# A change to a kernel

A Trainium2 kernel in Tile. Each change is traced through the code before it is run; then its result is given, and at the end why.

## The inputs

From the reference program:

~~~python
kernel_name = 'mk_adaln_ffn_d2_seqx_r4_058f0b'
~~~

The reference program's inputs, by name, type and shape:

~~~text
x: float32 [32, 64, 1024]
itok_B_0_7: int32 [32]
itok_B_78_3631: int32 [32]
L0_cond_W: float32 [1024, 1024]
L0_cond_Wr: float32 [8, 1024]
L0_cond_A: float32 [8, 16, 1024]
L0_cond_B: float32 [8, 1024, 16]
L0_ffn_Wq: float32 [64, 1024]
L0_ffn_Wr: float32 [48, 64]
L0_ffn_aux_keys: float32 [256, 64]
L0_ffn_aux_values: float32 [256, 1024]
L0_ffn_Wvd: float32 [64, 1024]
L0_ffn_Wvu: float32 [1024, 64]
L0_ffn_Wu1: float32 [256, 1024]
L0_ffn_bu1: float32 [256]
L0_ffn_Wu2: float32 [1, 256]
L0_ffn_bu2: float32 [1]
L0_ffn_gate_w1: float32 []
L0_ffn_gate_bias: float32 []
L0_ffn_log_rel: float32 [256]
L1_cond_log_dt: float32 [64]
L1_cond_C: float32 [64, 64, 2]
L1_cond_log_A_real: float32 [64, 64]
L1_cond_A_imag: float32 [64, 64]
L1_cond_D: float32 [64]
L1_ffn_c1_w: float32 [16, 1024]
L1_ffn_c2_w: float32 [3584, 16]
L1_ffn_w1: float32 [3584, 1024]
L1_ffn_w2t: float32 [3584, 1024]
~~~

## The kernel

This version passes the check below.

~~~python
import dataclasses
import math
from contextlib import ExitStack
import numpy as np
import concourse.bass as bass
import concourse.tile as tile
from concourse import mybir
from concourse.bass import ds
from concourse._compat import with_exitstack
from concourse.masks import make_identity
F32 = mybir.dt.float32
F32R = mybir.dt.float32r
BF16 = mybir.dt.bfloat16
F16 = mybir.dt.float16
I32 = mybir.dt.int32
AF = mybir.ActivationFunctionType
ALU = mybir.AluOpType
AX = mybir.AxisListType
PE = mybir.EngineType.PE
PSUM = bass.MemoryType.PSUM
DRAM = bass.MemoryType.DRAM
P = 128
KT = 8
NCH = 4
CT = 512
NH = 64
NB = 32
KZ = 1152
KOFF = 127
RG = 4
NG = 7
BIG = 1.0e30
MARK = -3.0e38
MAGIC = 12582912.0
TWO_PI = 6.283185
INV2PI = 1.0 / (2.0 * math.pi)
def _bits12(v):
    m, e = math.frexp(v)
    return math.ldexp(round(m * 4096.0) / 4096.0, e)
C_H = _bits12(INV2PI)
C_M = _bits12(INV2PI - C_H)
C_L = INV2PI - C_H - C_M
LN2_H = 0.693359375
LN2_L = math.log(2.0) - LN2_H
@with_exitstack
def _program(ctx: ExitStack, tc: tile.TileContext, a: dict, out: bass.AP):
    nc = tc.nc
    V, S, G, T, D = nc.vector, nc.scalar, nc.gpsimd, nc.tensor, nc.sync
    def f(ap):
        return ap.bitcast(F32)
    const = ctx.enter_context(tc.tile_pool(name="const", bufs=1))
    ps = ctx.enter_context(tc.tile_pool(name="ps", bufs=2, space=PSUM))
    dram = ctx.enter_context(tc.tile_pool(name="dram", bufs=1, space=DRAM))
    def psum(tag, name, bufs=2):
        return ps.tile([P, CT], F32, tag=tag, name=name, bufs=bufs)
    def split(src, hi, lo, lo_eng):
        S.copy(hi, src)
        lo_eng.tensor_tensor(out=lo, in0=src, in1=f(hi), op=ALU.subtract)
    XC = dram.tile([NCH, P, 8, KT, NH], F32, name="XC")
    Y = dram.tile([NCH, KT, P, CT], F32, name="Y")
    KZS = dram.tile([NH, 2, KZ], F16, name="KZS")
    WTS = dram.tile([KT, P, 2, KT * P], F32, name="WTS")
    WVS = dram.tile([P, 2, KT * P], F32, name="WVS")
    W1S = dram.tile([28, P, 2, KT * P], F16, name="W1S")
    W2S = dram.tile([NG, KT, P, 2, RG * P], F16, name="W2S")
    C2S = dram.tile([NG, P, CT], F32, name="C2S")
    sh = ctx.enter_context(tc.tile_pool(name="sh", bufs=2))
    ident = const.tile([P, P], F32, name="ident")
    make_identity(nc, ident)
    identr = const.tile([P, P], F32R, name="identr")
    V.tensor_copy(identr, ident)
    lmask = const.tile([P, KT, NB], F32, name="lmask")
    perm = const.tile([1, NB], I32, name="perm")
    kc = const.tile([1, NCH], I32, name="kc")
    wn = const.tile([P, 57], F32, name="wn")
    xn = const.tile([P, 32], F32, name="xn")
    yn = const.tile([P, 16], F32, name="yn")
    up = const.tile([P, 8], F32, name="up")
    dn = const.tile([P, 8], F32, name="dn")
    fac = const.tile([P, NH], F32, name="fac")
    low = const.tile([P, 16, 64], F32, name="low")
    ga = const.tile([P, 16], F32, name="ga")
    zs = const.tile([P, 16], F32, name="zs")
    iK = const.tile([P, NH], F32, name="iK")
    ones = const.tile([P, P], F32, name="ones")
    V.memset(ones, 1.0)
    expo = const.tile([P, NH], I32, name="expo")
    G.iota(expo, pattern=[[0, NH]], base=0x7F800000, channel_multiplier=0)
    keep = const.tile([P, CT], BF16, name="keep")
    V.memset(keep, 1.0)
    V.memset(keep.rearrange("p (n s) -> p n s", s=64)[:, :, 0:1], 0.0)
    def t2k(tag, name, dt=F32, bufs=2):
        return sh.tile([P, CT], dt, tag=tag, name=name, bufs=bufs)
    def t1k(tag, name, bufs=2):
        return sh.tile([P, 256], F32, tag=tag, name=name, bufs=bufs)
    def ts(o, i, s1_, op0, s2_=None, op1=None):
        if op1 is None:
            V.tensor_scalar(out=o, in0=i, scalar1=s1_, scalar2=None, op0=op0)
        else:
            V.tensor_scalar(out=o, in0=i, scalar1=s1_, scalar2=s2_, op0=op0, op1=op1)
    def tt(o, x, y, op):
        V.tensor_tensor(out=o, in0=x, in1=y, op=op)
    def stt(o, x, s, y, op0, op1):
        V.scalar_tensor_tensor(out=o, in0=x, scalar=s, in1=y, op0=op0, op1=op1)
    def pow2(up, down, bound, n):
        ts(down, bound, 1.0e-30, ALU.max)
        e = down.bitcast(I32)
        tt(e, e, expo[:, :n], ALU.bitwise_and)
        ts(up.bitcast(I32), e, -1.0, ALU.mult, float((254 + 14) << 23), ALU.add)
        ts(e, e, float(14 << 23), ALU.subtract)
    def pmax(m, n, name):
        pt = psum("m", name)
        T.transpose(pt[0:n, 0:P], m, ident)
        mm = sh.tile([8, 1], F32, tag="mm", name="mm" + name)
        V.tensor_reduce(out=mm[0:n], in_=pt[0:n, 0:P], axis=AX.X, op=ALU.max)
        dg = sh.tile([8, 8], F32, tag="dg", name="dg" + name)
        ts(dg[0:n, 0:n], ident[0:n, 0:n], mm[0:n], ALU.mult)
        T.matmul(pt[:, P : P + n], ones[0:n, :], dg[0:n, 0:n], start=True, stop=True, skip_group_check=True)
        return pt[:, P : P + n]
    def root(o, i):
        S.activation(o, i, AF.Sqrt)
        ts(o, o, 1.02, ALU.mult)
    def w_stage(pool, shape, src, scr, tag, name, bufs, eng):
        st_ = pool.tile([P, 1088], F32, tag="stg", name="s" + name)
        n = math.prod(shape[2:])
        D.dma_start(st_[:, :n], src)
        w = pool.tile(shape, F32R, tag=tag, name=name, bufs=bufs)
        split(st_[:, :n], w[:, 0], w[:, 1], eng)
        if scr is not None:
            G.dma_start(scr, f(w))
        return w
    pa_ctx = ExitStack()
    ac = pa_ctx.enter_context(tc.tile_pool(name="ac", bufs=1))
    kp = pa_ctx.enter_context(tc.tile_pool(name="kp", bufs=1))
    aw = pa_ctx.enter_context(tc.tile_pool(name="aw", bufs=2))
    def load(pool, shape, src, name, tag=None, dt=F32, bufs=None):
        t = pool.tile(shape, dt, tag=tag or name, name=name, bufs=bufs)
        D.dma_start(t, src)
        return t
    def stage(shape, src, name):
        t = aw.tile([P, 1088], F32, tag="stg", name=name)
        n = math.prod(shape[1:])
        v = t[: shape[0], :n]
        if len(shape) == 3:
            v = v.rearrange("p (a b) -> p a b", b=shape[2])
        D.dma_start(v, src)
        return v
    awr = ac.tile([P, KT, 272], F32R, name="awr")
    uqh = ac.tile([P, KT, 322], F32R, name="uqh")
    uql = ac.tile([P, KT, 320], F32R, name="uql")
    bth = ac.tile([P, 1024], F32R, name="bth")
    btl = ac.tile([P, 1024], F32R, name="btl")
    xk = {}
    wk = {}
    lenc = load(ac, [NB, 1], a["lenc"], "lenc", dt=I32)
    lens = load(ac, [NB, NB], a["lens"], "lens", dt=I32)
    langs = load(ac, [NB, 1], a["langs"], "langs", dt=I32)
    sf = ac.tile([NB, 4], F32, name="sf")
    lcol, gcol, bcol, rank = (sf[:, i : i + 1] for i in range(4))
    V.tensor_copy(lcol, lenc)
    V.tensor_copy(gcol, langs)
    si = ac.tile([NB, NB + 1], I32, name="si")
    G.iota(si[:, 0:NB], pattern=[[1, NB]], base=0, channel_multiplier=0)
    G.iota(si[:, NB : NB + 1], pattern=[[0, 1]], base=0, channel_multiplier=1)
    V.tensor_copy(bcol, si[:, NB : NB + 1])
    io = ac.tile([NB, NB], F32, name="io")
    V.tensor_copy(io, si[:, 0:NB])
    lrow = ac.tile([NB, NB], F32, name="lrow")
    V.tensor_copy(lrow, lens)
    so = ac.tile([NB, NB], F32, name="so")
    ts(so, lrow, lcol, ALU.is_equal)
    stt(so, io, bcol, so, ALU.is_lt, ALU.mult)
    stt(so, lrow, lcol, so, ALU.is_gt, ALU.add)
    V.tensor_reduce(out=rank, in_=so, axis=AX.X, op=ALU.add)
    slot = ac.tile([NB, NB], F32, name="slot")
    ts(slot, io, rank, ALU.is_equal)
    psl = psum("m", "psl")
    sw = ac.tile([NB, 2, P], F32, name="sw")
    V.tensor_copy(sw[:, 0, :], bcol.to_broadcast([NB, P]))
    V.tensor_copy(sw[:, 1, :], lcol.to_broadcast([NB, P]))
    T.matmul(psl[:, 0:NB], sw[:, 0, :], slot, start=True, stop=True)
    T.matmul(psl[:, NB : 2 * NB], sw[:, 1, :], slot, start=True, stop=True, skip_group_check=True)
    V.tensor_copy(perm, psl[0:1, 0:NB])
    lensf = ac.tile([P, NB], F32, name="lensf")
    V.tensor_copy(lensf, psl[:, NB : 2 * NB])
    li = ac.tile([P, KT], I32, name="li")
    G.iota(li, pattern=[[P, KT]], base=0, channel_multiplier=0)
    lf = ac.tile([P, KT], F32, name="lf")
    V.tensor_copy(lf, li)
    kq_ = ac.tile([1, NCH, KT], F32, name="kq_")
    tt(kq_, lensf[0:1, 0:NB:8].unsqueeze(2).to_broadcast([1, NCH, KT]), lf[0:1, :].unsqueeze(1).to_broadcast([1, NCH, KT]), ALU.is_gt)
    kf = ac.tile([1, NCH], F32, name="kf")
    V.tensor_reduce(out=kf, in_=kq_, axis=AX.X, op=ALU.add)
    ts(kf, kf, -1.0, ALU.add, 0.0, ALU.max)
    V.tensor_copy(kc, kf)
    ei = ac.tile([NB, 8], F32, name="ei")
    ts(ei, io[:, 0:8], gcol, ALU.is_equal, 5.0, ALU.mult)
    lbias = ac.tile([P, 16, 8], F32, name="lbias")
    def prep_lang(c):
        pl = psum("m", f"plang{c}")
        for t in range(4):
            e = aw.tile([NB, 2, NH], F32, tag="le", name=f"le{c}_{t}")
            s0 = c * 8 + t * 2
            V.tensor_copy(e, slot[:, s0 : s0 + 2].unsqueeze(2).to_broadcast([NB, 2, NH]))
            T.matmul(pl[:, t * 8 : t * 8 + 8], e.rearrange("b s h -> b (s h)"), ei, start=True, stop=True, skip_group_check=True)
        V.tensor_copy(lbias[:, c * 4 : c * 4 + 4, :], pl[:, 0:32].rearrange("p (t e) -> p t e", e=8))
    def load_x(c, q):
        h = aw.tile([P, 2, CT], F32R, tag="xh", name=f"xh{c}_{q}", bufs=5)
        l = aw.tile([P, 2, CT], F32R, tag="xl", name=f"xl{c}_{q}", bufs=5)
        for s in range(0, 8, 2):
            t = t2k("xr", f"xs{c}_{q}_{s}", bufs=3).rearrange("p (s k h) -> p s k h", s=4, k=2)[:, 0:2]
            for j in range(2):
                D.dma_start(t[:, j], a["xb"][ds(bslot[c * 8 + s + j], 1), :, 2 * q : 2 * q + 2].rearrange("o p k h -> (o p) k h"))
            hs = slice(s * NH, (s + 2) * NH)
            split(t.rearrange("p s k h -> p k s h"), h[:, :, hs].rearrange("p k (s h) -> p k s h", h=NH), l[:, :, hs].rearrange("p k (s h) -> p k s h", h=NH), V)
        for k in range(2):
            xk[c, q * 2 + k] = (h[:, k, :], l[:, k, :])
    bslot = {}
    def load_slots(c):
        for s in range(8):
            bslot[c * 8 + s] = nc.sync.value_load(perm[0:1, c * 8 + s : c * 8 + s + 1], min_val=0, max_val=NB - 1)
    def load_w(c, o):
        if c == 0:
            wk[c, o] = w_stage(aw, [P, 2, KT * P], a["WT"][o], WTS[o], "wt", f"wt{c}_{o}", 2, V)
        else:
            wk[c, o] = aw.tile([P, 2, KT * P], F32R, tag="wt", name=f"wt{c}_{o}", bufs=2)
            D.dma_start(f(wk[c, o]), WTS[o])
    st = stage([P, KT, 136], a["AWr"], "awrs")
    split(st, awr[:, :, 0:136], awr[:, :, 136:272], V)
    load_slots(0)
    for q in range(4):
        load_x(0, q)
    load_w(0, 0)
    st = stage([P, 1024], a["Bt"], "bts")
    split(st, bth, btl, G)
    def prep_uq():
        V.tensor_copy(uqh[:, :, 320:322], ones[:, 0:16].rearrange("p (k t) -> p k t", t=2))
        for k0, k1 in ((0, 3), (3, 6), (6, 8)):
            st = stage([P, k1 - k0, 320], a["U1Q"][:, k0:k1, :], f"uqs{k0}")
            split(st, uqh[:, k0:k1, 0:320], uql[:, k0:k1, :], G)
    lrel = load(ac, [P, 256], a["lrel"], "lrel")
    bu1 = load(ac, [P, 256], a["bu1"], "bu1")
    wu2 = load(ac, [P, 256], a["Wu2"], "wu2")
    sc = load(ac, [P, 3], a["sc"], "sc")
    mkh = ac.tile([P, CT], F32R, name="mkh")
    mkl = ac.tile([P, CT], F32R, name="mkl")
    vvm = ac.tile([P, 2, 256], F32R, name="vvm")
    s1 = ac.tile([P, 16], F32, name="s1")
    s2 = ac.tile([P, 16], F32, name="s2")
    le = ac.tile([P, 16], F32, name="le")
    def prep_mask():
        lj = ac.tile([P, KT], I32, name="lj")
        G.iota(lj, pattern=[[P, KT]], base=0, channel_multiplier=1)
        lg_ = ac.tile([P, KT], F32, name="lg_")
        V.tensor_copy(lg_, lj)
        for i in range(KT):
            ts(lmask[:, i, :], lensf, lg_[:, i : i + 1], ALU.is_gt)
    def prep_memory():
        kw = stage([P, 432], a["kw"], "kw")
        keysT, wr2T, wr2d = kw[:, 0:256], kw[0:64, 256:304], kw[0:48, 304:432]
        mkt = aw.tile([P, 1088], F32, tag="stg", name="mkt")
        mkf, rkT = mkt[:, 0:CT], mkt[0:48, CT : CT + 256]
        pr = psum("m", "prk")
        T.matmul(pr[:48, :256], wr2T, keysT[:64, :], start=True, stop=True)
        S.copy(rkT, pr[:48, :256])
        pm = psum("m", "pmk")
        T.matmul(pm[:, :256], wr2d, rkT, start=True, stop=True)
        ts(mkf[:, :256], pm[:, :256], 1.0 / math.sqrt(48.0), ALU.mult)
        ts(mkf[:, 256:], keysT, 0.125, ALU.mult)
        split(mkf, mkh, mkl, V)
        pv = psum("m", "pvv")
        for k0, k1 in ((0, 3), (3, 6), (6, 8)):
            st = stage([P, k1 - k0, 320], a["avw"][:, k0:k1, :], f"avs{k0}")
            for k in range(k0, k1):
                for s in range(2):
                    T.matmul(pv[:, s * 256 : s * 256 + 64], st[:, k - k0, s * P : (s + 1) * P], st[:, k - k0, 256:320], start=k == 0 and s == 0, stop=k == KT - 1 and s == 1, skip_group_check=True)
        for s in range(2):
            src = pv[:, s * 256 : s * 256 + 64]
            S.copy(vvm[:, s, 0:64], src)
            tt(vvm[:, s, 64:128], src, f(vvm[:, s, 0:64]), ALU.subtract)
        V.tensor_copy(vvm[:, :, 128:256], f(vvm[:, :, 0:128]))
    def prep_pred():
        st = stage([P, KT * P], a["c1rep"], "c1s")
        V.tensor_reduce(out=wn[:, 56:57], in_=st, axis=AX.X, op=ALU.max, apply_absolute_value=True)
        for j in range(0, NG, 2):
            n = min(2, NG - j)
            st = stage([P, n, CT], a["c2st"][:, j : j + n, :], f"c2s{j}")
            for i in range(n):
                ct = t2k("xr", f"c2r{j + i}", F32R, 3)
                S.copy(ct, st[:, i])
                G.tensor_tensor(out=ct[64:128, :], in0=st[64:128, i], in1=f(ct[64:128, :]), op=ALU.subtract)
                D.dma_start(C2S[j + i], f(ct))
    def norms(j):
        st = stage([P, 1024], a["w1n"][j] if j < 28 else a["w2n"][j - 28], f"wn{j}")
        jk = aw.tile([P, 1024], BF16, tag="sq", name=f"junk{j}")
        S.activation(jk, st, AF.Square, accum_out=wn[:, j : j + 1])
    def w_scales():
        m3 = aw.tile([P, 3], F32, name="m3", bufs=1)
        for i in range(2):
            V.tensor_reduce(out=m3[:, i : i + 1], in_=wn[:, i * 28 : i * 28 + 28], axis=AX.X, op=ALU.max)
        V.tensor_copy(m3[:, 2:3], wn[:, 56:57])
        pm = pmax(m3, 3, "pwn")
        b3 = aw.tile([P, 3], F32, name="b3", bufs=1)
        root(b3[:, 0:2], pm[:, 0:2])
        V.tensor_copy(b3[:, 2:3], pm[:, 2:3])
        pow2(up[:, 0:3], dn[:, 0:3], b3, 3)
    _knum = [0]
    def kt(shape, tag, dt=F32, bufs=1):
        _knum[0] += 1
        return kp.tile(shape, dt, tag=tag, name=f"{tag}_{_knum[0]}", bufs=bufs)
    def rnd(o, i):
        ts(o, i, MAGIC, ALU.add)
        ts(o, o, MAGIC, ALU.subtract)
    def expm1_parts(x, n):
        q, r, p_ = (kt([P, 2 * NH], f"e_{i}")[:, :n] for i in "qrp")
        si = kt([P, 2 * NH], "e_i", I32)[:, :n]
        em = kt([P, 2 * NH], "e_em")[:, :n]
        ex = kt([P, 2 * NH], "e_ex", bufs=2)[:, :n]
        ts(q, x, -87.0, ALU.max, 88.0, ALU.min)
        ts(r, q, 1.0 / math.log(2.0), ALU.mult)
        rnd(p_, r)
        stt(r, p_, -LN2_H, q, ALU.mult, ALU.add)
        stt(r, p_, -LN2_L, r, ALU.mult, ALU.add)
        ts(q, p_, 127.0, ALU.add, 8388608.0, ALU.mult)
        V.tensor_copy(si, q)
        s = si.bitcast(F32)
        cs = [1.0 / math.factorial(i) for i in range(1, 10)]
        ts(p_, r, cs[8], ALU.mult, cs[7], ALU.add)
        for i in range(6, -1, -1):
            tt(p_, p_, r, ALU.mult)
            ts(p_, p_, cs[i], ALU.add)
        tt(p_, p_, r, ALU.mult)
        tt(p_, p_, s, ALU.mult)
        ts(q, s, -1.0, ALU.add)
        tt(em, p_, q, ALU.add)
        tt(ex, p_, s, ALU.add)
        return em, ex
    def wrap(o, i):
        r = kt(list(i.shape), f"wr{i.shape[-1]}_{len(i.shape)}")
        rnd(r, i)
        tt(o, i, r, ALU.subtract)
    dre = fh = fl = al_ = be_ = offs = qf = pf = kd = dpd = None
    def prep_k():
        nonlocal dre, fh, fl, al_, be_, offs, qf, pf, kd, dpd
        half = slice(0, 64), slice(64, 128)
        ldt = load(kp, [P, NH], a["ldt"], "ldt")
        lar = load(kp, [P, NH], a["lAr"], "lar")
        aim = load(kp, [P, NH], a["Aim"], "aim")
        c0t = load(kp, [P, NH], a["C0"], "c0t")
        c1t = load(kp, [P, NH], a["C1"], "c1t")
        dpd = load(kp, [P, 16], a["Dp"], "dpd")
        lg = kt([P, 2 * NH], "lg")
        V.tensor_copy(lg[:, :NH], ldt)
        V.tensor_copy(lg[:, NH:], lar)
        _, ex = expm1_parts(lg, 2 * NH)
        dt = kt([P, NH], "dt")
        V.tensor_copy(dt, ex[:, :NH])
        are = kt([P, NH], "are")
        ts(are, ex[:, NH:], -1.0, ALU.mult)
        dre = kt([P, NH], "dre")
        tt(dre, are, dt, ALU.mult)
        dim_ = kt([P, NH], "dim")
        tt(dim_, aim, dt, ALU.mult)
        em, ex = expm1_parts(dre, NH)
        ah = kt([P, NH], "ah", F32R)
        V.tensor_copy(ah, dim_)
        al = kt([P, NH], "al")
        tt(al, dim_, f(ah), ALU.subtract)
        fh = kt([P, NH], "fh")
        fl = kt([P, NH], "fl")
        t0 = kt([P, NH], "t0")
        t1 = kt([P, NH], "t1")
        ts(t0, f(ah), C_H, ALU.mult)
        rnd(t1, t0)
        tt(t0, t0, t1, ALU.subtract)
        ts(t1, t0, 4096.0, ALU.mult)
        rnd(t1, t1)
        ts(fh, t1, 1.0 / 4096.0, ALU.mult)
        tt(fl, t0, fh, ALU.subtract)
        ts(t0, al, C_H, ALU.mult)
        rnd(t1, t0)
        tt(t0, t0, t1, ALU.subtract)
        ts(t1, f(ah), C_M, ALU.mult)
        tt(t0, t0, t1, ALU.add)
        ts(t1, f(ah), C_L, ALU.mult)
        stt(t1, al, C_M, t1, ALU.mult, ALU.add)
        tt(t0, t0, t1, ALU.add)
        tt(fl, fl, t0, ALU.add)
        th = kt([P, NH], "th")
        tt(th, fh, fl, ALU.add)
        wrap(th, th)
        sn = kt([P, NH], "sn")
        S.activation(sn, th, AF.Sin, scale=TWO_PI)
        sh = kt([P, NH], "sh")
        S.activation(sh, th, AF.Sin, scale=TWO_PI / 2)
        nr = kt([P, NH], "nr")
        ni = kt([P, NH], "ni")
        tt(sh, sh, sh, ALU.mult)
        ts(t0, sh, -2.0, ALU.mult, 1.0, ALU.add)
        tt(nr, em, t0, ALU.mult)
        stt(nr, sh, -2.0, nr, ALU.mult, ALU.add)
        tt(ni, ex, sn, ALU.mult)
        br = kt([P, NH], "br")
        bi = kt([P, NH], "bi")
        tt(t0, nr, are, ALU.mult)
        tt(t1, ni, aim, ALU.mult)
        tt(br, t0, t1, ALU.add)
        tt(t0, ni, are, ALU.mult)
        tt(t1, nr, aim, ALU.mult)
        tt(bi, t0, t1, ALU.subtract)
        tt(t0, are, are, ALU.mult)
        tt(t1, aim, aim, ALU.mult)
        tt(t0, t0, t1, ALU.add)
        V.reciprocal(t0, t0)
        ts(t0, t0, 2.0, ALU.mult)
        tt(br, br, t0, ALU.mult)
        tt(bi, bi, t0, ALU.mult)
        ctr = kt([P, NH], "ctr")
        cti = kt([P, NH], "cti")
        tt(t0, br, c0t, ALU.mult)
        tt(t1, bi, c1t, ALU.mult)
        tt(ctr, t0, t1, ALU.subtract)
        tt(t0, br, c1t, ALU.mult)
        tt(t1, bi, c0t, ALU.mult)
        tt(cti, t0, t1, ALU.add)
        stt(t0, ctr, -1.0, ctr, ALU.mult, ALU.max)
        stt(t1, cti, -1.0, cti, ALU.mult, ALU.max)
        tt(t0, t0, t1, ALU.add)
        pb_ = psum("m", "pbound")
        T.matmul(pb_[:, :NH], ones, t0, start=True, stop=True)
        drep = load(kp, [P, NH], a["Drep"], "drep")
        stt(t1, drep, -1.0, drep, ALU.mult, ALU.max)
        tt(t1, t1, pb_[:, :NH], ALU.add)
        sK = kt([P, NH], "sK")
        pow2(sK, iK, t1, NH)
        for j in range(4):
            js = slice(j * 32, (j + 1) * 32)
            tt(dpd[js, :], dpd[js, :], sK[js, j::4], ALU.mult)
        tt(ctr, ctr, sK, ALU.mult)
        tt(cti, cti, sK, ALU.mult)
        al_ = kt([P, NH], "alpha")
        be_ = kt([P, NH], "beta")
        V.tensor_copy(al_[half[0], :], ctr[half[0], :])
        ts(al_[half[1], :], cti[half[1], :], -1.0, ALU.mult)
        ts(be_[half[0], :], cti[half[0], :], -1.0, ALU.mult)
        ts(be_[half[1], :], ctr[half[1], :], -1.0, ALU.mult)
        offs = kt([P, 1], "offs")
        V.memset(offs[half[0], :], 0.25)
        V.memset(offs[half[1], :], 0.0)
        qi = kt([P, 32], "qi", I32)
        G.iota(qi, pattern=[[1, 32]], base=0, channel_multiplier=0)
        qf = kt([P, 32], "qf")
        V.tensor_copy(qf, qi)
        pf = kt([P, 32], "pf")
        ts(pf, qf, 32.0, ALU.mult)
        zero = kt([NH, 2, KOFF + 1], "zero", F16)
        V.memset(zero, 0.0)
        D.dma_start(KZS[:, :, 0:KOFF], zero[:, :, 0:KOFF])
        kd = kt([P, 16, 32], "kd")
    HB = 4
    def ktables(hb):
        hs = slice(hb * HB, (hb + 1) * HB)
        sh3 = [P, HB, 32]
        def bh(t):
            return t[:, hs].unsqueeze(2).to_broadcast(sh3)
        def bq(t):
            return t.unsqueeze(1).to_broadcast(sh3)
        def angle(o, idx):
            x = kt(sh3, "x1")
            tt(x, bh(fh), bq(idx), ALU.mult)
            wrap(x, x)
            tt(o, bh(fl), bq(idx), ALU.mult)
            tt(o, o, x, ALU.add)
        zq = kt(sh3, "zq", bufs=2)
        tr = kt(sh3, "tr", bufs=2)
        an = kt(sh3, "an")
        de = kt(sh3, "de", bufs=2)
        angle(an, qf)
        ts(an, an, offs, ALU.add)
        wrap(an, an)
        S.activation(zq, an, AF.Sin, scale=TWO_PI)
        tt(de, bh(dre), bq(qf), ALU.mult)
        S.activation(de, de, AF.Exp)
        tt(zq, zq, de, ALU.mult)
        an2 = kt(sh3, "an")
        angle(an2, pf)
        wrap(an2, an2)
        S.activation(tr, an2, AF.Sin, scale=TWO_PI)
        co = kt(sh3, "co", bufs=2)
        ts(an2, an2, 0.25, ALU.add)
        wrap(an2, an2)
        S.activation(co, an2, AF.Sin, scale=TWO_PI)
        tt(co, co, bh(al_), ALU.mult)
        tt(tr, tr, bh(be_), ALU.mult)
        tt(tr, tr, co, ALU.add)
        de2 = kt(sh3, "de", bufs=2)
        tt(de2, bh(dre), bq(pf), ALU.mult)
        S.activation(de2, de2, AF.Exp)
        tt(tr, tr, de2, ALU.mult)
        return tr, zq
    def kblocks(hb, tr, zq):
        for g2 in range(HB // 4):
            g = hb * (HB // 4) + g2
            pk = psum("m", f"pk{g}")
            T.matmul(
                pk[:, :P],
                tr[:, g2 * 4 : g2 * 4 + 4, :].rearrange("p h q -> p (h q)"),
                zq[:, g2 * 4 : g2 * 4 + 4, :].rearrange("p h q -> p (h q)"),
                start=True,
                stop=True,
            )
            for j in range(4):
                V.tensor_copy(kd[j * 32 : (j + 1) * 32, g, :], pk[j * 32 : (j + 1) * 32, j * 32 : (j + 1) * 32])
    def kstore():
        tt(kd[:, :, 0], kd[:, :, 0], dpd, ALU.add)
        khl = kt([P, 2, 16, 32], "khl", F16)
        S.copy(khl[:, 0], kd)
        tt(khl[:, 1], kd, khl[:, 0], ALU.subtract)
        for j in range(4):
            for i in range(2):
                d3 = bass.AP(tensor=KZS.tensor, offset=KZS.offset + j * 2 * KZ + i * KZ + KOFF, ap=[[32, 32], [8 * KZ, 16], [1, 32]])
                D.dma_start(d3, khl[j * 32 : (j + 1) * 32, i])
    tm = {}
    def gates(c):
        hg = []
        for t in range(4):
            pg = psum("m", f"pg{c}_{t}")
            for k in range(KT):
                for i in range(2):
                    T.matmul(pg[:, :272], xk[c, k][i][:, t * P : (t + 1) * P], awr[:, k, :], start=k == 0 and i == 0, stop=k == KT - 1 and i == 1)
            s = aw.tile([P, 136], F32, tag="gs", name=f"gs{c}_{t}")
            S.copy(s, pg[:, 136:272])
            tt(s, s, pg[:, 0:136], ALU.add)
            lgt = aw.tile([P, 8], F32, tag="lgt", name=f"lgt{c}_{t}")
            tt(lgt, s[:, 128:136], lbias[:, c * 4 + t, :], ALU.add)
            mx = aw.tile([P, 8], F32, tag="mx", name=f"mx{c}_{t}")
            V.max(mx, lgt)
            m1 = aw.tile([P, 1], F32, tag="m1", name=f"m1{c}_{t}")
            ts(m1, mx[:, 0:1], -1.0, ALU.mult)
            V.memset(mx[:, 2:8], MARK)
            rp = aw.tile([P, 8], F32, tag="rp", name=f"rp{c}_{t}")
            V.match_replace(rp, mx, lgt, MARK)
            ee = aw.tile([P, 8], F32, tag="ee", name=f"ee{c}_{t}")
            S.activation(ee, lgt, AF.Exp, bias=m1, scale=1.0)
            tt(rp, rp, lgt, ALU.not_equal)
            tt(ee, ee, rp, ALU.mult)
            V.tensor_reduce(out=m1, in_=ee, axis=AX.X, op=ALU.add)
            V.reciprocal(m1, m1)
            ts(ee, ee, m1, ALU.mult, 2.0, ALU.mult)
            h = aw.tile([P, 8, 16], F32, tag="hg", name=f"hg{c}_{t}", bufs=4)
            tt(h, s[:, 0:128].rearrange("p (e r) -> p e r", r=16), ee.unsqueeze(2).to_broadcast([P, 8, 16]), ALU.mult)
            hg.append(h)
        return hg
    def hgT(c, hg):
        pt = psum("m", f"phg{c}")
        for t in range(4):
            T.transpose(pt[:, t * P : (t + 1) * P], hg[t].rearrange("p e r -> p (e r)"), ident)
        hh = aw.tile([P, CT], F32R, tag="hgh", name=f"hgh{c}", bufs=1)
        hl = aw.tile([P, CT], F32R, tag="hgl", name=f"hgl{c}", bufs=1)
        split(pt, hh, hl, V)
        return hh, hl
    def base_w(c, o):
        pb = psum("b", f"pb{c}_{o}")
        w = wk[c, o]
        first = True
        for k in range(KT):
            xh, xl = xk[c, k]
            T.matmul(pb, w[:, 0, k * P : (k + 1) * P], xh, start=first, stop=False)
            first = False
            T.matmul(pb, w[:, 0, k * P : (k + 1) * P], xl, start=False, stop=False)
            T.matmul(pb, w[:, 1, k * P : (k + 1) * P], xh, start=False, stop=False)
        return pb
    def base_lora(c, o, pb, hgt, acc):
        os_ = slice(o * P, (o + 1) * P)
        hh, hl = hgt
        T.matmul(pb, bth[:, os_], hh, start=False, stop=False)
        T.matmul(pb, bth[:, os_], hl, start=False, stop=False)
        T.matmul(pb, btl[:, os_], hh, start=False, stop=True)
        ch = aw.tile([P, CT], F32R, tag="ch", name=f"ch{c}_{o}", bufs=3)
        cl = aw.tile([P, CT], F32R, tag="cl", name=f"cl{c}_{o}", bufs=3)
        split(pb, ch, cl, V)
        sq = acc if o == 0 else aw.tile([P, CT], F32, tag="sq", name=f"sq{c}_{o}")
        S.activation(sq, pb, AF.Square)
        if o:
            G.tensor_tensor(out=acc, in0=acc, in1=sq, op=ALU.add)
        xc = t2k("hf", f"xc{c}_{o}")
        xh, xl = xk[c, o]
        tt(xc, pb, f(xh), ALU.add)
        G.tensor_tensor(out=xc, in0=xc, in1=f(xl), op=ALU.add)
        G.dma_start(XC[c, :, :, o, :], xc.rearrange("p (s h) -> p s h", h=NH))
        return ch, cl
    def tokm(c, o, chl, pts):
        ch, cl = chl
        for t in range(4):
            tsl = slice(t * P, (t + 1) * P)
            T.matmul(pts[t][:, :322], ch[:, tsl], uqh[:, o, :], start=o == 0, stop=False)
            T.matmul(pts[t][:, :320], ch[:, tsl], uql[:, o, :], start=False, stop=False)
            T.matmul(pts[t][:, :322], cl[:, tsl], uqh[:, o, :], start=False, stop=o == KT - 1)
    def evac_tokm(c, pts, acc):
        st = {"q": t2k("rst", f"q{c}", F32R)}
        for t in range(4):
            i = c * 4 + t
            pt = pts[t]
            q = st["q"][:, t * P : (t + 1) * P]
            split(pt[:, 256:320], q[:, 0:64], q[:, 64:128], V)
            V.tensor_copy(s1[:, i : i + 1], pt[:, 320:321])
            u = t1k("sa", f"u{i}")
            tt(u, pt[:, 0:256], bu1, ALU.add)
            S.activation(u, u, AF.Gelu_apprx_tanh)
            tt(u, u, wu2, ALU.mult)
            V.tensor_reduce(out=le[:, i : i + 1], in_=u, axis=AX.X, op=ALU.add)
        st["acc"] = acc
        return st
    def sumsq(c, st):
        p2 = psum("m", f"p2{c}")
        for t in range(4):
            T.matmul(p2[:, 2 * t : 2 * t + 2], st["acc"][:, t * P : (t + 1) * P], ones[:, 0:2], start=True, stop=True)
        V.tensor_copy(s2[:, c * 4 : c * 4 + 4], p2[:, 0:8:2])
    def qT(c, st):
        pq = psum("m", f"pq{c}")
        for t in range(4):
            T.transpose(pq[:, t * P : (t + 1) * P].bitcast(F32R), st["q"][:, t * P : (t + 1) * P], identr)
        qt = t2k("c2", f"qt{c}", F32R)
        S.copy(qt, pq)
        st["qt"] = qt
    def scores(c, st, t):
        i = c * 4 + t
        pp = psum("m", f"pp{i}")
        T.matmul(pp, st["qt"][:, t * P : (t + 1) * P], mkh, start=True, stop=False)
        T.matmul(pp, st["qt"][:, t * P : (t + 1) * P], mkl, start=False, stop=True)
        rs = t1k("eq", f"rs{i}")
        at = t1k("cn", f"at{i}")
        tt(rs, pp[:, 0:256], lrel, ALU.add)
        tt(at, pp[:, 256:512], lrel, ALU.add)
        mx = sh.tile([P, 8], F32, tag="bmx", name=f"mxs{i}")
        V.max(mx, rs)
        rp = t1k("mk", f"rps{i}", 3)
        V.match_replace(rp, mx, rs, MARK)
        tt(rp, rp, rs, ALU.not_equal)
        tt(at, at, rp, ALU.mult)
        ts(rp, rp, -1.0, ALU.add, BIG, ALU.mult)
        tt(at, at, rp, ALU.add)
        m1 = sh.tile([P, 1], F32, tag="m1", name=f"m1s{i}")
        V.tensor_reduce(out=m1, in_=at, axis=AX.X, op=ALU.max)
        ts(m1, m1, -1.0, ALU.mult)
        ew = t1k("sb", f"ew{i}")
        S.activation(ew, at, AF.Exp, bias=m1, scale=1.0, accum_out=zs[:, i : i + 1])
        st.setdefault("ew", {})[t] = ew
    def lowmm(c, st, t):
        i = c * 4 + t
        pe = psum("m", f"pe{i}")
        for s in range(2):
            T.transpose(pe[:, s * P : (s + 1) * P], st["ew"][t][:, s * P : (s + 1) * P], ident)
        ehl = t2k("hf", f"ehl{i}", F32R)
        eh, el = ehl[:, 0:256], ehl[:, 256:512]
        split(pe[:, :256], eh, el, V)
        pl = psum("m", f"pl{i}")
        n = 0
        for s in range(2):
            for e in (eh, el):
                T.matmul(pl[:, :256], e[:, s * P : (s + 1) * P], vvm[:, s, :], start=n == 0, stop=n == 3)
                n += 1
        t_ = sh.tile([P, 64], F32, tag="lt", name=f"lt{i}")
        S.copy(t_, pl[:, 64:128])
        tt(low[:, i, :], t_, pl[:, 0:64], ALU.add)
    def gate_all():
        def g16(name):
            return aw.tile([P, 16], F32, tag=name, name=name, bufs=1)
        mean = g16("mean")
        var = g16("var")
        ts(mean, s1, 1.0 / 1024.0, ALU.mult)
        tt(mean, mean, mean, ALU.mult)
        stt(var, s2, 1.0 / 1024.0, mean, ALU.mult, ALU.subtract)
        ts(var, var, 0.0, ALU.max)
        lv = g16("lv")
        S.activation(lv, var, AF.Ln, bias=1.0, scale=1.0)
        tot = aw.tile([P, 1], F32, name="tot", bufs=1)
        V.tensor_reduce(out=tot, in_=lv, axis=AX.X, op=ALU.add)
        sg = g16("sg")
        S.activation(sg, le, AF.Sigmoid, bias=sc[:, 0:1], scale=1.0)
        pm_ = psum("m", "ptot")
        T.matmul(pm_[:, 0:1], ones, tot, start=True, stop=True)
        ts(tot, pm_[:, 0:1], 1.0 / 2048.0, ALU.mult, 1.0e-6, ALU.add)
        V.reciprocal(tot, tot)
        ts(lv, lv, tot, ALU.mult, 0.5, ALU.mult)
        u = g16("uu")
        stt(u, sg, 2.5, lv, ALU.mult, ALU.add)
        ts(u, u, 0.0, ALU.max, 5.0, ALU.min)
        ts(u, u, 0.5, ALU.subtract, 1.0 / 1.5, ALU.mult)
        ts(u, u, 0.0, ALU.max, 1.0, ALU.min)
        ts(u, u, sc[:, 1:2], ALU.mult, sc[:, 2:3], ALU.add)
        S.activation(ga, u, AF.Sigmoid)
        stt(ga, ga, 0.05, ga, ALU.is_ge, ALU.mult)
    prev = None
    kq = []
    for c in range(NCH):
        prep_lang(c)
        hg = gates(c)
        if c == 0:
            load_w(0, 1)
            prep_uq()
        pts = [psum(f"t{t}", f"pt{c}_{t}", 1) for t in range(4)]
        acc = aw.tile([P, CT], F32, tag="acc", name=f"acc{c}", bufs=1)
        pb = {}
        chl = {}
        for o in range(KT):
            pb[o] = base_w(c, o)
            if o >= 1 and o + 1 < KT:
                load_w(c, o + 1)
            if o == 0 and prev:
                sumsq(c - 1, prev)
                qT(c - 1, prev)
            if o == 1:
                hgt = hgT(c, hg)
                chl[0] = base_lora(c, 0, pb[0], hgt, acc)
            if o >= 1:
                chl[o] = base_lora(c, o, pb[o], hgt, acc)
                tokm(c, o - 1, chl[o - 1], pts)
            if prev and 1 <= o <= 4:
                scores(c - 1, prev, o - 1)
            if prev and 3 <= o <= 6:
                lowmm(c - 1, prev, o - 3)
            if c == 0:
                if o == 2:
                    prep_memory()
                elif o == 4:
                    prep_k()
                elif o == 5:
                    prep_mask()
                elif o == 6:
                    prep_pred()
            else:
                hb = (c - 1) * 8 + o
                if hb < 16:
                    kq.append((hb, *ktables(hb)))
                if kq and (len(kq) > 1 or hb >= 16):
                    kblocks(*kq.pop(0))
                for j in range(7):
                    n = (hb * 56) // 24
                    if n + j < ((hb + 1) * 56) // 24:
                        norms(n + j)
            if c + 1 < NCH and o == 6:
                load_slots(c + 1)
                load_x(c + 1, 0)
            if c + 1 < NCH and o == 7:
                for q in range(1, 4):
                    load_x(c + 1, q)
                load_w(c + 1, 0)
        if c + 1 < NCH:
            load_w(c + 1, 1)
        tokm(c, 7, chl[7], pts)
        prev = evac_tokm(c, pts, acc)
        if c == 3:
            kstore()
    w_stage(aw, [P, 2, KT * P], a["WvuT"], WVS, "wt", "wv", 2, V)
    sumsq(NCH - 1, prev)
    gate_all()
    w_scales()
    qT(NCH - 1, prev)
    for t in range(4):
        scores(NCH - 1, prev, t)
        if t:
            lowmm(NCH - 1, prev, t - 1)
    lowmm(NCH - 1, prev, 3)
    pa_ctx.close()
    dc = ctx.enter_context(tc.tile_pool(name="dc", bufs=1))
    dw = ctx.enter_context(tc.tile_pool(name="dw", bufs=2))
    x1 = dc.tile([P, NB, KT, NH], F32, name="x1")
    c1 = dc.tile([P, 2, KT * P], F16, name="c1")
    toe = {}
    cv_ctx = ExitStack()
    cv = cv_ctx.enter_context(tc.tile_pool(name="cv", bufs=3))
    def ytile(name, shape, dt):
        return dw.tile(shape, dt, tag="y", name=name)
    for c in range(NCH):
        D.dma_start(x1[:, c * 8 : (c + 1) * 8], XC[c])
    wv = ytile("wv", [P, 2, KT * P], F32R)
    D.dma_start(f(wv), WVS)
    def residual(c):
        gz = sh.tile([P, 4], F32, tag="gz", name=f"gz{c}")
        tsl = slice(c * 4, (c + 1) * 4)
        V.reciprocal(gz, zs[:, tsl])
        tt(gz, gz, ga[:, tsl], ALU.mult)
        lg = t1k("sa", f"lg{c}").rearrange("p (t v) -> p t v", v=64)
        tt(lg, low[:, tsl, :], gz.unsqueeze(2).to_broadcast([P, 4, 64]), ALU.mult)
        lr = t2k("rst", f"lr{c}", F32R).rearrange("p (t v) -> p t v", v=P)
        split(lg, lr[:, :, 0:64], lr[:, :, 64:128], V)
        pq = psum("m", f"plo{c}")
        for t in range(4):
            T.transpose(pq[:, t * P : (t + 1) * P].bitcast(F32R), lr[:, t, :], identr)
        lt = t2k("c2", f"lowT{c}", F32R)
        S.copy(lt, pq)
        for o in range(KT):
            os_ = slice(o * P, (o + 1) * P)
            pd = psum("b", f"pd{c}_{o}")
            T.matmul(pd, wv[:, 0, os_], lt, start=True, stop=False)
            T.matmul(pd, wv[:, 1, os_], lt, start=False, stop=True)
            xv = x1[:, c * 8 : (c + 1) * 8, o, :]
            tt(xv, xv, pd.rearrange("p (s h) -> p s h", h=NH), ALU.add)
            jk = sh.tile([P, 8, NH], BF16, tag="eq", name=f"jx{c}_{o}")
            S.activation(jk, xv, AF.Square, accum_out=xn[:, c * 8 + o : c * 8 + o + 1])
    def x_scale():
        m1 = sh.tile([P, 1], F32, tag="m1", name="mxn")
        V.tensor_reduce(out=m1, in_=xn, axis=AX.X, op=ALU.max)
        pm = pmax(m1, 1, "pxn")
        b1 = sh.tile([P, 1], F32, tag="m1", name="bxn")
        root(b1, pm)
        pow2(up[:, 3:4], dn[:, 3:4], b1, 1)
        ts(fac, iK, dn[:, 3:4], ALU.mult)
    def load_toe(h):
        t_ = cv.tile([P, 2, 1024], F16, tag="toe", name=f"toe{h}")
        D.dma_start(t_, bass.AP(tensor=KZS.tensor, offset=KZS.offset + h * 2 * KZ, ap=[[1, P], [KZ, 2], [1, 1024]]))
        toe[h] = t_
    def conv(q):
        yb = ytile(f"yb{q}", [P, KT, NCH, P], F32)
        for hh in range(16):
            h = q * 16 + hh
            for n in range(h, min(h + 3, NH)):
                if n not in toe:
                    load_toe(n)
            t_ = toe[h]
            u_ = cv.tile([P, 2, KT, NB], F16, tag="u", name=f"u{h}")
            src = x1[:, :, :, h].rearrange("p s i -> p i s")
            S.activation(u_[:, 0], src, AF.Copy, scale=up[:, 3:4])
            stt(u_[:, 1], src, up[:, 3:4], u_[:, 0], ALU.mult, ALU.subtract)
            pc = psum(f"t{h % 2}", f"pc{h}", 1)
            p3 = pc[:, :256].rearrange("p (i b) -> p i b", b=NB)
            for d in range(8):
                ds_ = slice(d * P, (d + 1) * P)
                for w, i in ((0, 0), (0, 1), (1, 0)):
                    T.matmul(p3[:, d:8, :], t_[:, w, ds_], u_[:, i, 0 : 8 - d, :], start=d == 0 and w == 0 and i == 0, stop=d == 7 and w == 1, skip_group_check=True)
            stt(
                yb[:, :, :, hh * 8 : hh * 8 + 8].rearrange("p i c s -> p (i c) s"),
                pc[:, :256].rearrange("p (n s) -> p n s", s=8),
                fac[:, h : h + 1],
                lmask.rearrange("p i (c s) -> p (i c) s", s=8),
                ALU.mult,
                ALU.mult,
            )
            if hh % 4 == 3:
                V.tensor_reduce(out=yn[:, q * 4 + hh // 4 : q * 4 + hh // 4 + 1], in_=yb[:, :, :, (hh - 3) * 8 : hh * 8 + 8].rearrange("p i c s -> p (i c) s"), axis=AX.XY, op=ALU.max, apply_absolute_value=True)
        for c in range(NCH):
            G.dma_start(Y[c, :, :, q * P : (q + 1) * P].rearrange("k p t -> p k t"), yb[:, :, c, :])
    def y_scale():
        m1 = sh.tile([P, 1], F32, tag="m1", name="myn")
        V.tensor_reduce(out=m1, in_=yn, axis=AX.X, op=ALU.max)
        pm = pmax(m1, 1, "pyn")
        pow2(up[:, 4:5], dn[:, 4:5], pm, 1)
        ts(dn[:, 5:6], dn[:, 0:1], dn[:, 1:2], ALU.mult)
        ts(dn[:, 5:6], dn[:, 5:6], dn[:, 4:5], ALU.mult, 2.0**20, ALU.mult)
    yt = {}
    def load_y(c):
        y_ = ytile(f"y{c}", [P, 2, KT, CT], F16)
        for k in range(KT):
            st = t2k("xr", f"ys{c}_{k}", bufs=3)
            D.dma_start(st, Y[c, k])
            S.activation(y_[:, 0, k], st, AF.Copy, scale=up[:, 4:5])
            stt(y_[:, 1, k], st, up[:, 4:5], y_[:, 0, k], ALU.mult, ALU.subtract)
        yt[c] = y_
    def rstack(c):
        pr_ = psum("m", f"pr{c}")
        n = 0
        for k in range(KT):
            for w, i in ((0, 0), (0, 1), (1, 0)):
                T.matmul(pr_, c1[:, w, k * P : (k + 1) * P], yt[c][:, i, k], start=n == 0, stop=n == 23)
                n += 1
        s = t2k("rst", f"rst{c}", F32R)
        S.copy(s, pr_)
        for q in (1, 3):
            qs = slice(q * 32, (q + 1) * 32)
            tt(s[qs, :], pr_[qs, :], f(s[qs, :]), ALU.subtract)
        return s
    for h in range(3):
        load_toe(h)
    for c in range(NCH):
        residual(c)
    x_scale()
    for q in range(4):
        conv(q)
    cv_ctx.close()
    y_scale()
    load_y(0)
    dd = ctx.enter_context(tc.tile_pool(name="dd", bufs=2))
    mT = {}
    c2t = {}
    def inter(c, g, s, t_=range(4)):
        for t in t_:
            if t == 0:
                c2t[c, g] = t2k("c2", f"c2_{c}_{g}", F32R)
                D.dma_start(f(c2t[c, g]), C2S[g])
                mT[c, g] = dd.tile([P, RG, CT], BF16, tag="mT", name=f"mT{c}_{g}", bufs=3)
            c2, m = c2t[c, g], mT[c, g]
            pi = psum("m", f"pi{c}_{g}_{t}")
            T.matmul(pi, s[:, t * P : (t + 1) * P], c2, start=True, stop=True)
            p3 = pi.rearrange("p (n s) -> p n s", s=64)
            mx = sh.tile([P, 8], F32, tag="bmx", name=f"bmx{c}_{g}_{t}")
            V.tensor_reduce(out=mx, in_=p3, axis=AX.X, op=ALU.max)
            eq = sh.tile([P, CT], BF16, tag="eq", name=f"eq{c}_{g}_{t}")
            V.tensor_tensor(out=eq.rearrange("p (n s) -> p n s", s=64), in0=p3, in1=mx.unsqueeze(2).to_broadcast([P, 8, 64]), op=ALU.is_equal)
            cn = sh.tile([P, CT], BF16, tag="cn", name=f"cn{c}_{g}_{t}")
            V.tensor_tensor_scan(out=cn, data0=keep, data1=eq, initial=0.0, op0=ALU.mult, op1=ALU.add)
            mk = sh.tile([P, CT], BF16, tag="mk", name=f"mk{c}_{g}_{t}", bufs=3)
            stt(mk, cn, 1.0, eq, ALU.is_equal, ALU.mult)
            D.dma_start_transpose(m[:, :, t * P : (t + 1) * P], mk)
    ht = {}
    def w16(c, shape, src, scr, sc_, tag, name, bufs):
        w = dd.tile(shape, F16, tag=tag, name=name, bufs=bufs)
        if c:
            D.dma_start(w, scr)
            return w
        st_ = dd.tile(shape[:1] + shape[2:], F32, tag="stg", name="s" + name)
        D.dma_start(st_, src)
        S.activation(w[:, 0], st_, AF.Copy, scale=sc_)
        stt(w[:, 1], st_, sc_, w[:, 0], ALU.mult, ALU.subtract)
        G.dma_start(scr, w)
        return w
    kreg = {}
    def d1(c, g, r):
        rt = g * RG + r
        w = w16(c, [P, 2, KT * P], a["w1s"][rt], W1S[rt], up[:, 0:1], "w1", f"w1_{c}_{rt}", 4)
        pg = psum("b", f"pG{c}_{rt}")
        y_ = yt[c]
        def mm(k, j, **kw):
            w_, i = ((0, 0), (0, 1), (1, 0))[j]
            T.matmul(pg, w[:, w_, k * P : (k + 1) * P], y_[:, i, k], **kw)
        if c not in kreg:
            kreg[c] = nc.tensor.value_load(kc[0:1, c : c + 1], min_val=0, max_val=KT - 1)
        mm(0, 0, start=True, stop=False)
        mm(0, 1, start=False, stop=False)
        for arm in tc.Switch({PE: kreg[c]}, KT):
            for k in range(1, arm + 1):
                for j in range(3):
                    mm(k, j, start=False, stop=False)
        mm(0, 2, start=False, stop=True)
        hg_ = t2k("hg", f"hg{c}_{rt}")
        S.activation(hg_, pg, AF.Relu, scale=2.0**-20)
        hf = t2k("hf", f"hf{c}_{rt}")
        tt(hf, hg_, mT[c, g][:, r, :], ALU.mult)
        h_ = dd.tile([P, 2, CT], F16, tag="h", name=f"h{c}_{rt}", bufs=8)
        S.copy(h_[:, 0], hf)
        G.tensor_tensor(out=h_[:, 1], in0=hf, in1=h_[:, 0], op=ALU.subtract)
        ht[c, rt] = h_
    def d2(c, g, o):
        w = w16(c, [P, 2, RG * P], a["w2s"][g, o], W2S[g, o], up[:, 1:2], "w2", f"w2_{c}_{g}_{o}", 6)
        po = psum(f"t{2 + o % 2}", f"po{c}_{g}_{o}", 1)
        n = 0
        for r in range(RG):
            h_ = ht[c, g * RG + r]
            rs = slice(r * P, (r + 1) * P)
            for w_, i in ((0, 0), (0, 1), (1, 0)):
                T.matmul(po, w[:, w_, rs], h_[:, i, :], start=n == 0, stop=n == 3 * RG - 1)
                n += 1
        x3 = x1[:, c * 8 : (c + 1) * 8, o, :].rearrange("p s h -> p h s")
        stt(x3, po.rearrange("p (h s) -> p h s", s=8), dn[:, 5:6], x3, ALU.mult, ALU.add)
    def store(c, o0, o1):
        for s in range(8):
            n = c * 8 + s
            dst = out[ds(bslot[n], 1), :, o0:o1].rearrange("b p i h -> (b p) i h")
            D.dma_start(dataclasses.replace(dst, dep_tracking_offset=(n * P * KT + o0) * NH), x1[:, n, o0:o1])
    sc1 = dd.tile([P, KT * P], F32, tag="stg", name="sc1")
    D.dma_start(sc1, a["c1rep"])
    S.activation(c1[:, 0], sc1, AF.Copy, scale=up[:, 2:3])
    stt(c1[:, 1], sc1, up[:, 2:3], c1[:, 0], ALU.mult, ALU.subtract)
    rs_ = {0: rstack(0)}
    inter(0, 0, rs_[0])
    inter(0, 1, rs_[0])
    for n in range(NCH * NG + 1):
        c, g = divmod(n, NG)
        ci, gi = divmod(n + 2, NG)
        cp, gp = divmod(n - 1, NG)
        for r in range(RG):
            if n < NCH * NG:
                d1(c, g, r)
            if ci < NCH:
                inter(ci, gi, rs_[ci], range(r, r + 1))
            if n:
                d2(cp, gp, 2 * r)
                d2(cp, gp, 2 * r + 1)
            if n and gp == NG - 1 and r == 1 and cp == NCH - 1:
                store(cp, 0, 4)
        if n and gp == NG - 1:
            store(cp, 4 if cp == NCH - 1 else 0, 8)
        if c + 1 < NCH:
            if g == 3:
                load_y(c + 1)
            if g == 4:
                rs_[c + 1] = rstack(c + 1)
def _layout(i):
    def rep(v, n=P):
        return np.repeat(np.asarray(v).reshape(1, -1), n, axis=0)
    rev = np.arange(1024).reshape(8, P)[:, ::-1].reshape(-1)
    d = {}
    d["xb"] = i["x"].transpose(0, 2, 1)[:, rev].reshape(NB, KT, P, NH).transpose(0, 2, 1, 3)
    d["AWr"] = np.concatenate([i["L0_cond_A"].reshape(P, 1024), i["L0_cond_Wr"]], 0)[:, rev].T.reshape(8, P, 136).transpose(1, 0, 2)
    d["WT"] = i["L0_cond_W"][rev][:, rev].reshape(8, P, 8, P).transpose(0, 3, 2, 1).reshape(8, P, 1024)
    d["Bt"] = i["L0_cond_B"].transpose(0, 2, 1).reshape(P, 1024)[:, rev]
    d["langs"] = i["itok_B_0_7"].reshape(NB, 1)
    d["lenc"] = i["itok_B_78_3631"].reshape(NB, 1)
    d["lens"] = rep(i["itok_B_78_3631"], NB)
    d["w1n"] = i["L1_ffn_w1"].reshape(28, P, 1024)
    d["w2n"] = i["L1_ffn_w2t"].reshape(28, P, 1024)
    d["U1Q"] = np.concatenate([i["L0_ffn_Wu1"], i["L0_ffn_Wq"]], 0)[:, rev].T.reshape(8, P, 320).transpose(1, 0, 2)
    kw = np.zeros((P, 432), np.float32)
    kw[:, :256] = np.concatenate([i["L0_ffn_aux_keys"].T] * 2, 0)
    kw[:64, 256:304] = i["L0_ffn_Wr"].T
    kw[:48, 304:] = np.concatenate([i["L0_ffn_Wr"]] * 2, 1)
    d["kw"] = kw
    d["avw"] = np.concatenate([i["L0_ffn_aux_values"], i["L0_ffn_Wvd"]], 0).T.reshape(8, P, 320).transpose(1, 0, 2)
    d["WvuT"] = np.concatenate([i["L0_ffn_Wvu"][rev].T] * 2, 0)
    d["lrel"] = rep(i["L0_ffn_log_rel"])
    d["bu1"] = rep(i["L0_ffn_bu1"])
    d["Wu2"] = rep(i["L0_ffn_Wu2"])
    d["sc"] = rep(np.stack([i["L0_ffn_bu2"].reshape(()), i["L0_ffn_gate_w1"].reshape(()), i["L0_ffn_gate_bias"].reshape(())]))
    d["ldt"] = rep(i["L1_cond_log_dt"])
    for n, m in (("lAr", "log_A_real"), ("Aim", "A_imag")):
        d[n] = np.concatenate([i["L1_cond_" + m].T] * 2, 0)
    for n, j in (("C0", 0), ("C1", 1)):
        d[n] = np.concatenate([i["L1_cond_C"][:, :, j].T] * 2, 0)
    dp = np.zeros((4, 32, 16), np.float32)
    dp[:, 0, :] = i["L1_cond_D"].reshape(16, 4).T
    d["Dp"] = dp.reshape(P, 16)
    d["Drep"] = rep(i["L1_cond_D"])
    c1 = np.zeros((1024, 4, 32), np.float32)
    c1[:, :, :16] = i["L1_ffn_c1_w"].T[:, None, :]
    d["c1rep"] = c1.reshape(8, P, P).transpose(1, 0, 2).reshape(P, KT * P)
    c2 = np.zeros((4, 32, 3584), np.float32)
    c2[:, :16, :] = i["L1_ffn_c2_w"].T[None]
    d["c2st"] = c2.reshape(P, NG, CT)
    d["w1s"] = i["L1_ffn_w1"].reshape(28, P, 8, P).transpose(0, 3, 2, 1).reshape(28, P, 1024)
    d["w2s"] = i["L1_ffn_w2t"][:, rev].reshape(NG, RG, P, 8, P).transpose(0, 3, 2, 1, 4).reshape(NG, 8, P, RG * P)
    return {n: np.ascontiguousarray(v) for n, v in d.items()}, rev
def kernel(**inputs):
    import concourse.bacc as bacc
    from concourse.bass_utils import run_bass_kernel_spmd
    arrays, rev = _layout({n: np.asarray(v) for n, v in inputs.items()})
    nc = bacc.Bacc("TRN2", target_bir_lowering=False, num_devices=1)
    aps = {n: nc.dram_tensor(n, v.shape, mybir.dt.from_np(v.dtype), kind="ExternalInput").ap() for n, v in arrays.items()}
    out = nc.dram_tensor("out_0_dram", (NB, P, KT, NH), F32, kind="ExternalOutput").ap()
    with tile.TileContext(nc) as tc:
        _program(tc, aps, out)
    r = run_bass_kernel_spmd(nc, [arrays], core_ids=[0])
    o = np.asarray(r.results[0]["out_0_dram"])
    inv = np.argsort(rev)
    o = o.transpose(0, 3, 2, 1).reshape(NB, NH, 1024)
    return np.ascontiguousarray(o[:, :, inv])
~~~

## The check

Each version is built for the chip and then run in the instruction-level simulator with its race detector on. The run must end, and the outputs must be finite and agree with the reference within bounds. A version can fail by a data race, a semaphore race, a deadlock, NaN or inf, wrong values, a read of memory that it has not written, or a refusal by the build. The simulator fills memory that was never written with NaN and refuses most reads of bytes that still belong to an earlier tile. Tile gives a tile its slot at its first write; tiles of one tag take their slots in the order in which the code first writes them, while other ready work may be reordered; a deadlock over slots is found when the kernel is built. The race detector takes semaphore waits and drains, with what follows from them, as order. Queue order serves between TensorE's matmuls and transposes, except in the row-tile case below; on another engine it does not order a compute instruction's write after an earlier compute instruction's read, whatever the distance. It also counts as data races, when nothing orders them, two engines on one PSUM bank and 32-partition quadrant, reads included; two matmuls from different row tiles of one tiling mode into one bank and quadrant; and two Pool instructions in which different Q7 cores both read or both write the same 16 partitions, the cores being counted from each operand's start partition. A wait on an engine's compute instruction covers its earlier compute instructions. Most reads of SBUF or PSUM bytes last written under another tensor's name are refused, padding included.

## Change 1, to the kernel above

~~~diff
--- before.py
+++ after.py
@@ -694,7 +694,8 @@
     prev = None
     kq = []
     for c in range(NCH):
-        prep_lang(c)
+        if c == 0:
+            prep_lang(0)
         hg = gates(c)
         if c == 0:
             load_w(0, 1)
@@ -723,6 +724,9 @@
             if c == 0:
                 if o == 2:
                     prep_memory()
+                elif o == 3:
+                    for n in range(1, NCH):
+                        prep_lang(n)
                 elif o == 4:
                     prep_k()
                 elif o == 5:
@@ -942,7 +946,7 @@
         ht[c, rt] = h_
     def d2(c, g, o):
         w = w16(c, [P, 2, RG * P], a["w2s"][g, o], W2S[g, o], up[:, 1:2], "w2", f"w2_{c}_{g}_{o}", 6)
-        po = psum(f"t{2 + o % 2}", f"po{c}_{g}_{o}", 1)
+        po = psum(f"t{o % 4}", f"po{c}_{g}_{o}", 1)
         n = 0
         for r in range(RG):
             h_ = ht[c, g * RG + r]
@@ -962,13 +966,13 @@
     S.activation(c1[:, 0], sc1, AF.Copy, scale=up[:, 2:3])
     stt(c1[:, 1], sc1, up[:, 2:3], c1[:, 0], ALU.mult, ALU.subtract)
     rs_ = {0: rstack(0)}
-    inter(0, 0, rs_[0])
-    inter(0, 1, rs_[0])
     for n in range(NCH * NG + 1):
         c, g = divmod(n, NG)
         ci, gi = divmod(n + 2, NG)
         cp, gp = divmod(n - 1, NG)
         for r in range(RG):
+            if n == 0:
+                inter(0, r // 2, rs_[0], range(2 * r % 4, 2 * r % 4 + 2))
             if n < NCH * NG:
                 d1(c, g, r)
             if ci < NCH:
~~~

### Trace

1. The hunks in order.
 - a) `prep_lang(c)` at the head of the `c` loop becomes `if c == 0: prep_lang(0)`. It touches tag `le` (2 buffers), PSUM tag `m` and `lbias`.
 - b) At `c == 0`, `o == 3`, `prep_lang(n)` is called for n = 1, 2, 3. It touches the same tags, and `lbias` rows 4 to 15.
 - c) In `d2`, `po` moves from tags t2/t3 to `t{o % 4}`, that is t0 to t3, one bank each.
 - d) `inter(0, 0, ...)` and `inter(0, 1, ...)` before the `n` loop are removed.
 - e) In the loop, at `n == 0`, `inter(0, r // 2, rs_[0], range(2 * r % 4, 2 * r % 4 + 2))` is issued before `d1(0, 0, r)`. It touches tags `c2` (2), `mT` (3), `bmx`, `eq`, `cn`, `mk` and PSUM `m`.

2. Hunks a and b: is each `lbias` row written before `gates` reads it? `gates(c)` reads `lbias[:, c * 4 + t, :]`. For c = 0, rows 0 to 3 come from `prep_lang(0)` before `gates(0)`. For c = 1, rows 4 to 7 are written at c = 0, o = 3; c = 3 takes rows 12 to 15 from the same place. The inputs `slot` and `ei` sit in `ac` with one buffer and are written in the preamble, with no later write.

3. Do the three early calls strain slots? Each call takes one `m` tile, which its closing `V.tensor_copy(lbias...)` releases, and four `le` tiles, each consumed by its own matmul. No held `m` tile spans o = 3: `prep_memory` at o = 2 reads `pr`, `pm` and `pv` out before returning. The four matmuls into `pl` each use `start=True` on disjoint columns and add nothing further. The Trainium skill states that `first_mm` clears bits and not data, so the earlier columns survive.

4. Hunk c: bank count. Tags `m` 2, `b` 2 and t0 to t3 one each give 8 banks, as before. t0 and t1 were last held by `pc` in `conv`, which is complete in program order before any `d2`. For o = 0, 1, 4, 7 the tags are t0, t1, t0, t3. Each `po` is read by the one `stt` into `x3`, so the next user of that bank follows this read. The `start` flag at n == 0 opens each group in its own bank. This closes.

5. Hunk e, indices. Python evaluates `2 * r % 4` as (2r) % 4.
 - r = 0: group 0, t = 0, 1.
 - r = 1: group 0, t = 2, 3.
 - r = 2: group 1, t = 0, 1.
 - r = 3: group 1, t = 2, 3.

 Every (group, t) is covered once, and t = 0 comes first in each group, so `c2t` and `mT` exist when used.

6. Slot order. First writes in `c2` are now g0 (r = 0), g2 (r = 0, from the existing `inter(ci, gi, ...)`), then g1 (r = 2). g1 needs the slot of g0, whose last reader is t = 3 at r = 1, already issued. `mT` holds g0, g2 and g1, three tiles in three slots; g3 at n = 1 can take the slot g0 frees after `d1(0, 0, 3)`. No cycle is shown.

7. Does `d1(0, 0, r)` find its mask whole? `inter` writes `D.dma_start_transpose(m[:, :, t * P : (t + 1) * P], mk)`: one t fills all four r rows, but only 128 of the 512 token columns. `d1` reads `tt(hf, hg_, mT[c, g][:, r, :], ALU.mult)`, which is all 512 columns of row r.
 - At n = 0, r = 0, only t = 0 and 1 have been issued, so columns 0 to 255 are written. The read covers columns 0 to 511.
 - The transposes for columns 256 to 511 are issued at r = 1, after this read. Dependencies follow program order, so the later transposes become writes that wait for the earlier read; nothing makes the read wait for them.

8. Who else could have filled `mT[0, 0][:, 0, 256:512]`? It is the first tile of tag `mT` in pool `dd`, opened after `cv_ctx.close()`. There is no memset. Its bytes are either never written or left from an earlier pool under another name. Either way the multiply takes 256 bf16 columns on all 128 partitions that no write under this name has reached.

9. Other trips: at r = 1, t = 2 and 3 precede `d1(0, 0, 1)`, so that read is whole. `d1(0, 1, 0)` at n = 1 follows both halves of group 1. `d1(0, 2, 0)` at n = 2 follows the four t of group 2. Only the first trip is short.

10. Weighing: hunks a, b and c close. The short read in step 7 is fixed by program order and occurs on every schedule, before any output depends on it. The expected failure is a refused read of unwritten or stale bytes at the first `d1` mask multiply; NaN downstream would be only its consequence.

Verdict before the run: it reads memory that it has not written, or goes out of bounds (chance of passing: 3 in 100).

### Result

The version read memory that it had not written, or went out of bounds.

~~~text
RuntimeError: Attempt to read data for sbuf tensor mT0_0_7854 (id: 1232) accessed memory that's potentially conflicting with
  - toe61_7610 (line 815, id: 1209)
~~~

## Trying a fix

Steps 7 and 8 found this fault: mT0_0_7854 (id: 1232) is read on bytes still held under toe61_7610 (line 815, id: 1209). Group 0 must be whole before `d1(0, 0, 0)`; group 1 can stay spread, placed before group 2's first write to keep slot order.

~~~diff
--- before.py
+++ after.py
@@ -973,5 +973,7 @@
         for r in range(RG):
             if n == 0:
-                inter(0, r // 2, rs_[0], range(2 * r % 4, 2 * r % 4 + 2))
+                if r == 0:
+                    inter(0, 0, rs_[0])
+                inter(0, 1, rs_[0], range(r, r + 1))
             if n < NCH * NG:
                 d1(c, g, r)
~~~

All four transposes into `mT[0, 0]` now precede its first reader, and group 1 is complete after r = 3, before n = 1. First writes go g0, g1, g2: `mT` has three slots, and g2's `c2` tile can take the slot of the finished g0. Groups 1 and 2 interleave with both `c2` slots held, as is safe since g3 starts after both end. A fault in hunks a to c hidden by the first is the remaining risk, and looks small. Chance of passing: 90 in 100.

The patched version passed the check.

The run confirms that the read is whole once `inter(0, 0, rs_[0])` precedes it, and no second fault showed; the patched version was not run on a chip. "Group 0 must be whole before `d1(0, 0, 0)`" is too strict: only its `tt(hf, hg_, ...)` reads the mask. This cures the fault and gives up spreading group 0 over r. Its t = 2, 3 could also sit inside `d1`, before that multiply. No hunk was tested alone.

## Why change 1 failed

The deciding rule is the code's program order: Tile takes its dependencies from it, so a read waits for writes that stand before it and never for later ones. The check's rule on bytes last written under another tile's name then refuses the uncovered part. Before the change, `inter(0, 0, rs_[0])` ahead of the loop ran all four t. A chip would be harmed (not run): leftover bytes would serve as mask for 256 tokens of the first hidden tile.

The trace in hindsight. Step 7 decided it. Step 8 left two possibilities, never written or left from an earlier pool; the message settles it as a tile of the closed `cv` pool. The index table in step 5, the first-write order g0, g2, g1 in step 6, the later trips in step 9 and the bank count of 8 in step 4 hold for the failing version. The patched version returns to the order g0, g1, g2 and keeps the changes of steps 2 to 4, which passed together in its run.

To carry over. When a producer that fills a tile by pieces is interleaved with its consumer, list for each trip, the first above all, which pieces stand in the code before the consumer's read, and compare them with the full span that read takes.
